# Start-up of the pipelined FFN kernel: splitting the first activation load, overlapping tile 1's first projection group with the weight-bound phase, and moving the PSUM placement and colsum step to match

A Trainium2 kernel in raw Bass, reviewed for correctness before it was run.

## The reference

~~~python
import numpy as np
import jax
import jax.numpy as jnp
def _softmax(x, axis=-1):
    return jax.nn.softmax(x, axis=axis)
def _gelu(x):
    return jax.nn.gelu(x, approximate=True)
def _silu(x):
    return jax.nn.silu(x)
def _sigmoid(x):
    return jax.nn.sigmoid(x)
def _layernorm(x, axis=-1, eps=1e-05):
    m = jnp.mean(x, axis=axis, keepdims=True)
    v = jnp.var(x, axis=axis, keepdims=True)
    return (x - m) / jnp.sqrt(v + eps)
def _scatter_add(tgt, idx, src, axis=0):
    return tgt.at[idx].add(src)
def _segment_sum(src, seg, n):
    return jax.ops.segment_sum(src, seg, n)
kernel_name = 'mk_adaln_ffn_d1_seqx_r4_e15d12'
def setup_inputs(seed: int=0):
    np.random.seed(seed)
    _w = jnp.asarray
    def _rec_inputs():
        import jax
        import jax.numpy as jnp
        _rk = jax.random.key(seed)
        x = -0.000125 + 0.9999 * jax.random.normal(jax.random.fold_in(_rk, 1), (64, 64, 1024), jnp.float32)
        _lenS = 64 - jax.random.randint(jax.random.fold_in(_rk, 7), (64,), 0, max(1, 64 // 4) + 1, jnp.int32)
        _lenS2 = 64 - jax.random.randint(jax.random.fold_in(_rk, 8), (64,), 0, max(1, 64 // 4) + 1, jnp.int32)
        cond_128 = 0.0061147 + 1.02565 * jax.random.normal(jax.random.fold_in(_rk, 11), (64, 128), jnp.float32)
        return (x, cond_128)
    x, cond_128 = _rec_inputs()
    def _L0_cond_setup():
        import jax, jax.numpy as jnp
        import numpy as np
        K = 8
        T = 1.0
        D_EMBD = 128
        IN_C = 64
        OUT_C = 64
        BS = 32
        H = 1024
        HID = 128
        key = jax.random.key(seed)
        ks = jax.random.split(key, 10)
        s = lambda fan_in: 1.0 / np.sqrt(fan_in)
        return {'x': jax.random.normal(ks[0], (BS, IN_C, H), dtype=jnp.float32), 'embedding': jax.random.normal(ks[1], (BS, D_EMBD), dtype=jnp.float32), 'W0': jax.random.normal(ks[2], (D_EMBD, HID), dtype=jnp.float32) * s(D_EMBD), 'b0': jnp.zeros((HID,), dtype=jnp.float32), 'W1': jax.random.normal(ks[3], (HID, HID), dtype=jnp.float32) * s(HID), 'b1': jnp.zeros((HID,), dtype=jnp.float32), 'W2': jax.random.normal(ks[4], (HID, K), dtype=jnp.float32) * s(HID), 'b2': jnp.zeros((K,), dtype=jnp.float32), 'weight': jax.random.normal(ks[5], (K, OUT_C, IN_C, 1), dtype=jnp.float32) * s(IN_C), 'bias_k': jax.random.normal(ks[6], (K, OUT_C), dtype=jnp.float32) * 0.1}
    _L0_cond_all = _L0_cond_setup()
    _L0_cond_in = {k: v for k, v in _L0_cond_all.items() if k in ('W0', 'b0', 'W1', 'b1', 'W2', 'b2', 'weight', 'bias_k')}
    del _L0_cond_all
    def _L0_ffn_setup():
        import jax, jax.numpy as jnp
        import numpy as np
        RANKS = (8, 16, 32, 64)
        TOPK = 1
        SCALING = 1.0 / 4
        key = jax.random.key(seed)
        ks = jax.random.split(key, 7)
        D_IN, D_OUT, MAX_R, N_RANKS = (1024, 1024, 64, len(RANKS))
        B_, S_ = (4, 512)
        return {'hidden_states': jax.random.normal(ks[0], (B_, S_, D_IN), jnp.float32), 'W': jax.random.normal(ks[1], (D_OUT, D_IN), jnp.float32) * 0.02, 'b': jax.random.normal(ks[2], (D_OUT,), jnp.float32) * 0.02, 'A': jax.random.normal(ks[3], (MAX_R, D_IN), jnp.float32) * 0.02, 'B': jnp.zeros((D_OUT, MAX_R), jnp.float32) + jax.random.normal(ks[4], (D_OUT, MAX_R), jnp.float32) * 0.02, 'gate_w': jax.random.normal(ks[5], (N_RANKS, D_IN), jnp.float32) * 0.02, 'gate_b': jax.random.normal(ks[6], (N_RANKS,), jnp.float32) * 0.02}
    _L0_ffn_all = _L0_ffn_setup()
    _L0_ffn_in = {k: v for k, v in _L0_ffn_all.items() if k in ('W', 'b', 'A', 'B', 'gate_w', 'gate_b')}
    del _L0_ffn_all
    return {'x': x, 'cond_128': cond_128, 'L0_cond_W0': _L0_cond_in['W0'], 'L0_cond_b0': _L0_cond_in['b0'], 'L0_cond_W1': _L0_cond_in['W1'], 'L0_cond_b1': _L0_cond_in['b1'], 'L0_cond_W2': _L0_cond_in['W2'], 'L0_cond_b2': _L0_cond_in['b2'], 'L0_cond_weight': _L0_cond_in['weight'], 'L0_cond_bias_k': _L0_cond_in['bias_k'], 'L0_ffn_W': _L0_ffn_in['W'], 'L0_ffn_b': _L0_ffn_in['b'], 'L0_ffn_A': _L0_ffn_in['A'], 'L0_ffn_B': _L0_ffn_in['B'], 'L0_ffn_gate_w': _L0_ffn_in['gate_w'], 'L0_ffn_gate_b': _L0_ffn_in['gate_b']}
def reference(x, cond_128, L0_cond_W0, L0_cond_b0, L0_cond_W1, L0_cond_b1, L0_cond_W2, L0_cond_b2, L0_cond_weight, L0_cond_bias_k, L0_ffn_W, L0_ffn_b, L0_ffn_A, L0_ffn_B, L0_ffn_gate_w, L0_ffn_gate_b):
    import jax
    import jax.numpy as jnp
    def _L0_cond_ref(x, embedding, W0, b0, W1, b1, W2, b2, weight, bias_k):
        import jax, jax.numpy as jnp
        import numpy as np
        K = 8
        T = 1.0
        D_EMBD = 128
        IN_C = 64
        OUT_C = 64
        BS = 32
        H = 1024
        HID = 128
        h = jax.nn.gelu(embedding @ W0 + b0, approximate=False)
        h = jax.nn.gelu(h @ W1 + b1, approximate=False)
        att = jax.nn.softmax((h @ W2 + b2) / T, axis=-1)
        agg_w = jnp.einsum('bk,koi->boi', att, weight[..., 0])
        agg_b = att @ bias_k
        out = jnp.einsum('boi,bih->boh', agg_w, x) + agg_b[:, :, None]
        return out
    def _L0_ffn_ref(hidden_states, W, b, A, B, gate_w, gate_b):
        import jax, jax.numpy as jnp
        import numpy as np
        RANKS = (8, 16, 32, 64)
        TOPK = 1
        SCALING = 1.0 / 4
        bsz, seq, d_in = hidden_states.shape
        out = jnp.einsum('bsd,od->bso', hidden_states, W) + b
        x = hidden_states.reshape(-1, d_in)
        scores = x @ gate_w.T + gate_b
        probs = jax.nn.softmax(scores, axis=-1)
        routing_weights, selected = jax.lax.top_k(probs, TOPK)
        routing_weights = routing_weights / jnp.sum(routing_weights, axis=-1, keepdims=True)
        lora_outputs = jnp.stack([x @ A[:r, :].T @ B[:, :r].T for r in RANKS], axis=1)
        sel = jnp.take_along_axis(lora_outputs, selected[:, :, None], axis=1)
        final = jnp.sum(sel * routing_weights[:, :, None], axis=1)
        return out + final.reshape(bsz, seq, -1)
    x = x + _L0_ffn_ref(_L0_cond_ref(x, cond_128, L0_cond_W0, L0_cond_b0, L0_cond_W1, L0_cond_b1, L0_cond_W2, L0_cond_b2, L0_cond_weight, L0_cond_bias_k), L0_ffn_W, L0_ffn_b, L0_ffn_A, L0_ffn_B, L0_ffn_gate_w, L0_ffn_gate_b)
    return x
_drawn_inputs = setup_inputs
def setup_inputs(seed=0):
    import zlib
    import numpy as np
    out = dict(_drawn_inputs(seed))
    spreads = {'L0_cond_b0': (0.0, 0.8), 'L0_cond_b1': (0.0, 0.483), 'L0_cond_b2': (0.0, 0.445)}
    factors = {'L0_ffn_b': 2.883, 'L0_ffn_gate_w': 3.42, 'L0_ffn_gate_b': 8.0}
    for name, (base, spread) in spreads.items():
        noise = np.random.default_rng([zlib.crc32(name.encode()), seed]).standard_normal(out[name].shape)
        drawn = base * np.exp(spread * noise) if base else spread * noise
        out[name] = jnp.asarray(drawn.astype(out[name].dtype))
    for name, factor in factors.items():
        out[name] = (out[name] * factor).astype(out[name].dtype)
    return out
~~~

## The kernel before

This version passed the check below.

~~~python
from contextlib import ExitStack
import concourse.bass as bass
from concourse import mybir
F32 = mybir.dt.float32
F32R = mybir.dt.float32r
ALU = mybir.AluOpType
ACT = mybir.ActivationFunctionType
AX_X = mybir.AxisListType.X
P = 128
BANK = 512
RANKS = (8, 16, 32, 64)
def adaln_ffn(nc, x, xt, layer0, layer12, b2, kernels, bias_k, wag, b, bt, gate_b, out):
    NB, C, H = x.shape
    O = b.shape[0]
    R = bt.shape[0]
    E = gate_b.shape[0]
    K = bias_k.shape[0]
    HID = layer0.shape[0]
    T = NB * C // P
    KC = H // P
    RE = R + E
    NCOL = O + RE
    BANKS = 3
    CB = NCOL // BANKS
    UNROLL = 4
    ROW_BH, ROW_BL = 64, 96
    ORDER = (2, 0, 1)
    assert P == 2 * C and HID == P and NB == C and UNROLL % 2 == 0
    assert layer0.shape[1] == NB + HID + 1 and layer12.shape[1] == HID + K + 1 and wag.shape[1] == NCOL
    assert NCOL % (2 * BANKS) == 0 and CB <= BANK and O > (BANKS - 1) * CB
    assert len(RANKS) == E and RANKS[-1] == R == C and T % UNROLL == 0 and T * K <= BANK // 2 and 2 * T <= P
    x_t = x.rearrange("(t b) c h -> t (b c) h", b=2)
    out_t = out.rearrange("(t b) c h -> t (b c) h", b=2)
    with ExitStack() as ctx:
        def sb(name, shape, dt=F32):
            return ctx.enter_context(nc.sbuf_tensor(name, shape, dt))
        def sem(name):
            return ctx.enter_context(nc.semaphore(name))
        xin = sb("xin", [P, UNROLL, H])
        xtin = sb("xtin", [P, UNROLL, H])
        xth = sb("xth", [P, 2, H], F32R)
        xtl = sb("xtl", [P, 2, H], F32R)
        wraw = sb("wraw", [P, KC, NCOL])
        ysum = wraw[:, 0:2, 0:H]
        wh = sb("wh", [P, KC, NCOL], F32R)
        wl = sb("wl", [P, KC, NCOL], F32R)
        bt_h = sb("bt_h", [P, O], F32R)
        bt_l = sb("bt_l", [P, O], F32R)
        zh = sb("zh", [P, 2, CB], F32R)
        zl = sb("zl", [P, 2, CB], F32R)
        ident = sb("ident", [P, P])
        wsum = sb("wsum", [P, NCOL])
        colsum = sb("colsum", [P, NCOL])
        aggb = sb("aggb", [P, T, 1])
        bias = sb("bias", [P, NCOL])
        ubias = sb("ubias", [P, 2, RE])
        kern = sb("kern", [P, C, K])
        attp = sb("attp", [P, T, K])
        prod = sb("prod", [P, C, K])
        aggw = sb("aggw", [P, C])
        bd = sb("bd", [P, 2, 2, P], F32R)
        gbias = sb("gbias", [P, RE])
        u = sb("u", [P, RE])
        pmax = sb("pmax", [P, E])
        um = sb("um", [P, R])
        usplit = sb("usplit", [P, 2 * R])
        ut_hl = sb("ut_hl", [P, P], F32R)
        ut_h1 = sb("ut_h1", [P, P], F32R)
        cw0 = sb("cw0", [P, NB + HID + 1])
        condt, w0, b0_col = cw0[:, 0:NB], cw0[:, NB:NB + HID], cw0[:, NB + HID:]
        cw12 = sb("cw12", [P, HID + K + 1])
        w1, w2, b1_col = cw12[:, 0:HID], cw12[:, HID:HID + K], cw12[:, HID + K:]
        b2r = sb("b2r", [NB, K])
        bk = sb("bk", [K, C])
        h1t = sb("h1t", [P, NB])
        h2t = sb("h2t", [P, NB])
        logit = sb("logit", [NB, K])
        expo = sb("expo", [NB, K])
        att = sb("att", [NB, K])
        sm = sb("sm", [NB, 4])
        warm = sb("warm", [1, 2])
        attt = sb("attt", [K, 2, T])
        own = sb("own", [NB, 2, T])
        attd = sb("attd", [NB, 2 * T, K])
        ones = sb("ones", [P, P])
        bt_raw = sb("bt_raw", [P, O])
        brow = sb("brow", [P, O])
        p_out = ctx.enter_context(nc.psum_tensor("p_out", [P, 2, BANKS, BANK], F32))
        p_z = ctx.enter_context(nc.psum_tensor("p_z", [P, 2, BANK], F32))
        ps_h1 = p_out[:, 0, 0, 0:NB]
        ps_h2 = p_out[:, 0, 1, 0:NB]
        ps_logit = p_out[0:NB, 0, 0, P:P + K]
        ps_attt = p_out[0:K, 0, 2, 0:NB]
        ps_aggb = p_out[:, 0, 1, P:P + T]
        ps_attp = p_out[:, 0, 0, BANK // 2:BANK // 2 + T * K]
        s_ident = sem("s_ident")
        s_clear = sem("s_clear")
        s_cond0_in = sem("s_cond0_in")
        s_cond1_in = sem("s_cond1_in")
        s_cond2_in = sem("s_cond2_in")
        s_kern_in = sem("s_kern_in")
        s_bk_in = sem("s_bk_in")
        s_w_in = [sem(f"s_w_in{i}") for i in range(KC)]
        s_lora_in = sem("s_lora_in")
        s_gate_in = sem("s_gate_in")
        s_x_in = [sem(f"s_x_in{i}") for i in range(UNROLL)]
        s_xt_in = [sem(f"s_xt_in{i}") for i in range(UNROLL)]
        s_stored = [sem(f"s_stored{i}") for i in range(2)]
        s_cond_mm = sem("s_cond_mm")
        s_gelu = sem("s_gelu")
        s_sm = sem("s_sm")
        s_exp = sem("s_exp")
        s_att = sem("s_att")
        s_attt = sem("s_attt")
        s_attd = sem("s_attd")
        s_aggb = sem("s_aggb")
        s_attp = sem("s_attp")
        s_wh = sem("s_wh")
        s_wl = sem("s_wl")
        s_wsum = sem("s_wsum")
        s_colsum_mm = sem("s_colsum_mm")
        s_colsum = sem("s_colsum")
        s_bt_hi = sem("s_bt_hi")
        s_bt_lo = sem("s_bt_lo")
        s_b_lo = sem("s_b_lo")
        s_prod = sem("s_prod")
        s_aggw = sem("s_aggw")
        s_bdh = sem("s_bdh")
        s_bdl = sem("s_bdl")
        s_xth = sem("s_xth")
        s_xtl = sem("s_xtl")
        s_z = sem("s_z")
        s_zh = sem("s_zh")
        s_zl = sem("s_zl")
        s_mix = sem("s_mix")
        s_bias = sem("s_bias")
        s_ubias = sem("s_ubias")
        s_xb = sem("s_xb")
        s_chain = sem("s_chain")
        s_um = sem("s_um")
        s_ut = sem("s_ut")
        s_utc = sem("s_utc")
        s_lora = sem("s_lora")
        s_y = sem("s_y")
        CHAIN = 4
        block = ctx.enter_context(nc.Block())
        def follows(i, j, n):
            return not isinstance(i, int) or i * UNROLL + j >= n
        def precedes(i, j):
            return not isinstance(i, int) or i * UNROLL + j + 1 < T
        def run(engine, step, first):
            for t in range(1, first):
                step(0, t)
            loops = (T - 1 - first) // UNROLL
            with engine.Fori(0, loops) as i:
                for j in range(first, first + UNROLL):
                    step(i, j)
            for t in range(first + loops * UNROLL, T):
                step(t // UNROLL, t % UNROLL)
        def banks_before(i, j, m):
            return i * BANKS * UNROLL + (BANKS * j + m)
        def ring(j, m):
            return (BANKS * j + m) % 2
        def z_place(i, j, m):
            if not follows(i, j, 1) and m > 0:
                return p_out[:, 1, m - 1, 0:CB]
            return p_z[:, ring(j, m), 0:CB]
        def u_place(i, j):
            return p_z[:, ring(j, 1) if follows(i, j, 1) else ring(1, 1), 0:P]
        def bank_columns(n):
            return slice(n * CB, min((n + 1) * CB, O))
        @block.sync
        def _(sp):
            sp.dma_start(cw0[:, :], layer0).then_inc(s_cond0_in, 16)
            sp.dma_start(xtin[:, 0, :], xt[0]).then_inc(s_xt_in[0], 16)
            for k in range(KC):
                sp.dma_start(wraw[:, k, :], wag[k * P:(k + 1) * P, :]).then_inc(s_w_in[k], 16)
                if k == 0:
                    sp.dma_start(b2r[:, :], b2.partition_broadcast(NB)).then_inc(s_cond2_in, 16)
                    sp.dma_start(bk[:, :], bias_k).then_inc(s_bk_in, 16)
                if k == 5:
                    sp.dma_start(xtin[:, 1, :], xt[1]).then_inc(s_xt_in[1], 16)
            for h in (slice(0, C), slice(C, P)):
                sp.dma_start(kern[h, :, :], kernels).then_inc(s_kern_in, 16)
            sp.wait_ge(s_clear, 2)
            sp.dma_start(gbias[:, R:RE], gate_b.partition_broadcast(P)).then_inc(s_gate_in, 16)
            for r in (ROW_BH, ROW_BL):
                sp.dma_start(brow[r:r + 1, :], b.rearrange("(a o) -> a o", a=1)).then_inc(s_lora_in, 16)
            for h in (slice(0, R), slice(R, P)):
                sp.dma_start(bt_raw[h, :], bt).then_inc(s_lora_in, 16)
            sp.dma_start(xin[:, 0, :], x_t[0]).then_inc(s_x_in[0], 16)
            for t in range(1, UNROLL):
                if t >= 2:
                    sp.dma_start(xtin[:, t, :], xt[t]).then_inc(s_xt_in[t], 16)
                sp.dma_start(xin[:, t, :], x_t[t]).then_inc(s_x_in[t], 16)
            def store(i, j):
                sp.wait_ge(s_y, i * UNROLL + (j + 1))
                sp.dma_start(out_t[i * UNROLL + j], ysum[:, j % 2, :]).then_inc(s_stored[j % 2], 16)
            with sp.Fori(0, T // UNROLL - 1) as i:
                for j in range(UNROLL):
                    sp.wait_ge(s_xtl, i * UNROLL + (j + 1))
                    sp.dma_start(xtin[:, j, :], xt[i * UNROLL + (j + UNROLL)]).then_inc(s_xt_in[j], 16)
                    store(i, j)
                    sp.dma_start(xin[:, j, :], x_t[i * UNROLL + (j + UNROLL)]).then_inc(s_x_in[j], 16)
            for j in range(UNROLL - 1):
                store(T // UNROLL - 1, j)
            for m, n in enumerate(ORDER):
                cols = bank_columns(n)
                sp.wait_ge(s_y, T + m)
                sp.dma_start(out_t[T - 1][:, cols], ysum[:, (T - 1) % 2, cols]).then_inc(s_stored[(T - 1) % 2], 16)
            sp.wait_ge(s_stored[0], 16 * T // 2)
            sp.wait_ge(s_stored[1], 16 * (T // 2 + BANKS - 1))
        @block.gpsimd
        def _(pool):
            nc.gpsimd.memset(own[:, :, :], 0.0).then_inc(s_ident, 1)
            nc.gpsimd.memset(ident[:, :], 0.0).then_inc(s_ident, 1)
            pool.wait_ge(s_ident, 2)
            nc.gpsimd.affine_select(out=own[:, :, :], in_=own[:, :, :], compare_op=ALU.not_equal, fill=1.0, base=0,
                                    pattern=[[-1, 2], [-2, T]], channel_multiplier=1).then_inc(s_ident, 1)
            nc.gpsimd.affine_select(out=ident[:, :], in_=ident[:, :], compare_op=ALU.not_equal, fill=1.0, base=0,
                                    pattern=[[-1, P]], channel_multiplier=1).then_inc(s_ident, 1)
            nc.gpsimd.memset(gbias[:, :], 0.0).then_inc(s_clear, 1)
            nc.gpsimd.memset(brow[:, :], 0.0).then_inc(s_clear, 1)
            nc.gpsimd.memset(bd[:, :, :, :].bitcast(F32), 0.0).then_inc(s_clear, 1)
            nc.gpsimd.memset(ut_h1[:, :].bitcast(F32), 1.0).then_inc(s_clear, 1)
            pool.wait_ge(s_w_in[0], 16)
            for k in range(1, KC):
                pool.wait_ge(s_w_in[k], 16)
                if k > 1:
                    pool.wait_ge(s_wsum, k - 1)
                before = wraw[:, 0, :] if k == 1 else wsum[:, :]
                nc.gpsimd.tensor_tensor(wsum[:, :], before, wraw[:, k, :], ALU.add).then_inc(s_wsum, 1)
            pool.wait_ge(s_bt_hi, 2)
            pool.wait_ge(s_wsum, KC - 1)
            nc.gpsimd.tensor_tensor(bt_l[ROW_BL:ROW_BL + 1, :], brow[ROW_BL:ROW_BL + 1, :],
                                    bt_l[ROW_BL:ROW_BL + 1, :].bitcast(F32), ALU.subtract).then_inc(s_b_lo, 1)
            def biases(i, j):
                t = i * UNROLL + j
                if follows(i, j, 1):
                    pool.wait_ge(s_xb, t)
                nc.gpsimd.tensor_tensor(bias[:, O:NCOL], colsum[:, O:NCOL], aggb[:, t, :].broadcast_to([P, RE]),
                                        ALU.mult).then_inc(s_bias, 1)
                pool.wait_ge(s_bias, 2 * i * UNROLL + (2 * j + 1))
                if follows(i, j, 2):
                    pool.wait_ge(s_um, i * UNROLL + (j - 1))
                nc.gpsimd.tensor_tensor(ubias[:, j % 2, :], bias[:, O:NCOL], gbias[:, :], ALU.add).then_inc(s_ubias, 1)
                nc.gpsimd.tensor_tensor(bias[:, 0:O], colsum[:, 0:O], aggb[:, t, :].broadcast_to([P, O]),
                                        ALU.mult).then_inc(s_bias, 1)
                pool.wait_ge(s_bias, 2 * i * UNROLL + (2 * j + 2))
                pool.wait_ge(s_x_in[j % UNROLL], i * 16 + 16 * (j // UNROLL + 1))
                xs = xin[:, j % UNROLL, :]
                nc.gpsimd.tensor_tensor(xs, xs, bias[:, 0:O], ALU.add).then_inc(s_xb, 1)
            pool.wait_ge(s_gate_in, 16)
            pool.wait_ge(s_aggb, 1)
            pool.wait_ge(s_colsum, 1)
            pool.wait_ge(s_b_lo, 1)
            biases(0, 0)
            run(pool, biases, 2)
        @block.scalar
        def _(act):
            act.wait_ge(s_sm, 1)
            nc.scalar.activation(warm[:, 1:2], warm[:, 0:1], ACT.Gelu)
            act.dma_start(cw12[:, :], layer12).then_inc(s_cond1_in, 16)
            def w_hi(k):
                act.wait_ge(s_w_in[k], 16)
                nc.scalar.activation(wh[:, k, :], wraw[:, k, :], ACT.Copy).then_inc(s_wh, 1)
            def xt_hi(i, j):
                act.wait_ge(s_xt_in[j % UNROLL], i * 16 + 16 * (j // UNROLL + 1))
                if follows(i, j, 2):
                    act.wait_ge(s_z, banks_before(i, j - 1, 0))
                nc.scalar.activation(xth[:, j % 2, :], xtin[:, j % UNROLL, :], ACT.Copy).then_inc(s_xth, 1)
            def bd_hi(i, j):
                act.wait_ge(s_aggw, i * UNROLL + (j + 1))
                if follows(i, j, 2):
                    act.wait_ge(s_mix, banks_before(i, j - 1, 0))
                nc.scalar.activation(bd[0:C, j % 2, 0, 0:C], aggw[0:C, :], ACT.Copy)
                nc.scalar.activation(bd[C:P, j % 2, 0, C:P], aggw[C:P, :], ACT.Copy).then_inc(s_bdh, 1)
            def z_hi(i, j, m):
                act.wait_ge(s_z, banks_before(i, j, m + 1))
                if follows(i, j, 1) or m >= 2:
                    act.wait_ge(s_mix, banks_before(i, j, m - 1))
                nc.scalar.activation(zh[:, ring(j, m), :], z_place(i, j, m), ACT.Copy).then_inc(s_zh, 1)
            def u_transposed(i, j):
                act.wait_ge(s_ut, i * UNROLL + (j + 1))
                if follows(i, j, 1):
                    act.wait_ge(s_lora, i * UNROLL + j)
                src = u_place(i, j)
                nc.scalar.activation(ut_hl[:, :], src, ACT.Copy)
                nc.scalar.activation(ut_h1[0:R, :], src[0:R, :], ACT.Copy).then_inc(s_utc, 1)
            act.wait_ge(s_cond0_in, 16)
            act.wait_ge(s_cond_mm, 1)
            nc.scalar.activation(h1t[:, :], ps_h1, ACT.Gelu, bias=b0_col).then_inc(s_gelu, 1)
            act.wait_ge(s_cond1_in, 16)
            act.wait_ge(s_cond_mm, 2)
            nc.scalar.activation(h2t[:, :], ps_h2, ACT.Gelu, bias=b1_col).then_inc(s_gelu, 1)
            nc.scalar.activation(warm[:, 1:2], warm[:, 0:1], ACT.Exp)
            w_hi(0)
            act.wait_ge(s_sm, 4)
            nc.scalar.activation(expo[:, :], logit[:, :], ACT.Exp, bias=sm[:, 1:2],
                                 accum_out=sm[:, 2:3]).then_inc(s_exp, 1)
            for k in range(1, 6):
                w_hi(k)
            act.wait_ge(s_xth, 1)
            xt_hi(0, 1)
            w_hi(6)
            w_hi(7)
            act.wait_ge(s_lora_in, 16 * 4)
            nc.scalar.activation(bt_h[:, :], bt_raw[:, :], ACT.Copy).then_inc(s_bt_hi, 1)
            nc.scalar.activation(bt_l[R:P, :], brow[R:P, :], ACT.Copy).then_inc(s_bt_hi, 1)
            act.wait_ge(s_clear, 4)
            bd_hi(0, 0)
            z_hi(0, 0, 0)
            z_hi(0, 0, 1)
            z_hi(0, 0, 2)
            xt_hi(0, 2)
            bd_hi(0, 1)
            def step(i, j):
                if follows(i, j, 2):
                    z_hi(i, j - 1, 2)
                    if precedes(i, j):
                        xt_hi(i, j + 1)
                        bd_hi(i, j + 1)
                z_hi(i, j, 0)
                if not follows(i, j, 2):
                    act.wait_ge(s_colsum_mm, 1)
                    nc.scalar.activation(colsum[:, :].rearrange("p (a n) -> p a n", n=CB), p_out[:, 1, :, 0:CB],
                                         ACT.Copy).then_inc(s_colsum, 1)
                    bd_hi(i, j + 1)
                z_hi(i, j, 1)
                if not follows(i, j, 2):
                    u_transposed(i, j - 1)
                u_transposed(i, j)
            run(act, step, 2)
            z_hi(0, T - 1, 2)
        @block.vector
        def _(dve):
            def w_lo(k):
                dve.wait_ge(s_wh, k + 1)
                nc.vector.tensor_tensor(wl[:, k, :], wraw[:, k, :], wh[:, k, :].bitcast(F32),
                                        ALU.subtract).then_inc(s_wl, 1)
            def xt_lo(i, j):
                dve.wait_ge(s_xth, i * UNROLL + (j + 1))
                nc.vector.tensor_tensor(xtl[:, j % 2, :], xtin[:, j % UNROLL, :], xth[:, j % 2, :].bitcast(F32),
                                        ALU.subtract).then_inc(s_xtl, 1)
            def mixing_weights(i, j):
                t = i * UNROLL + j
                nc.vector.tensor_tensor(prod[:, :, :], kern[:, :, :],
                                        attp[:, t, :].unsqueeze(1).broadcast_to([P, C, K]), ALU.mult).then_inc(s_prod, 1)
                dve.wait_ge(s_prod, t + 1)
                nc.vector.reduce_sum(aggw[:, :], prod[:, :, :], AX_X).then_inc(s_aggw, 1)
            def bd_lo(i, j):
                dve.wait_ge(s_bdh, i * UNROLL + (j + 1))
                for h in (slice(0, C), slice(C, P)):
                    last = nc.vector.tensor_tensor(bd[h, j % 2, 1, h], aggw[h, :], bd[h, j % 2, 0, h].bitcast(F32),
                                                   ALU.subtract)
                last.then_inc(s_bdl, 1)
            def z_lo(i, j, m):
                dve.wait_ge(s_zh, banks_before(i, j, m + 1))
                at = ring(j, m)
                nc.vector.tensor_tensor(zl[:, at, :], z_place(i, j, m), zh[:, at, :].bitcast(F32),
                                        ALU.subtract).then_inc(s_zl, 1)
            def residual(i, j):
                dve.wait_ge(s_lora, i * UNROLL + (j + 1))
                dve.wait_ge(s_xb, i * UNROLL + (j + 1))
                if follows(i, j, 2):
                    dve.wait_ge(s_stored[j % 2], i * 16 * (UNROLL // 2) + 16 * (j // 2))
                full = (BANKS - 1) * CB
                nc.vector.tensor_tensor(ysum[:, j % 2, 0:full].rearrange("p (a n) -> p a n", n=CB),
                                        p_out[:, j % 2, 0:BANKS - 1, 0:CB],
                                        xin[:, j % UNROLL, 0:full].rearrange("p (a n) -> p a n", n=CB), ALU.add)
                nc.vector.tensor_tensor(ysum[:, j % 2, full:O], p_out[:, j % 2, BANKS - 1, 0:O - full],
                                        xin[:, j % UNROLL, full:O], ALU.add).then_inc(s_y, 1)
            def last_residual():
                q, slot = (T - 1) % 2, (T - 1) % UNROLL
                dve.wait_ge(s_stored[q], 16 * (T // 2 - 1))
                dve.wait_ge(s_xb, T)
                for m, n in enumerate(ORDER):
                    cols = bank_columns(n)
                    dve.wait_ge(s_lora, T + m)
                    nc.vector.tensor_tensor(ysum[:, q, cols], p_out[:, q, n, 0:cols.stop - cols.start],
                                            xin[:, slot, cols], ALU.add).then_inc(s_y, 1)
            def route(i, j):
                done = i * CHAIN * UNROLL + CHAIN * j
                dve.wait_ge(s_ubias, i * UNROLL + (j + 1))
                dve.wait_ge(s_mix, banks_before(i, j, 1))
                nc.vector.tensor_tensor(u[:, :], p_out[:, j % 2, BANKS - 1, CB - RE:CB], ubias[:, j % 2, :],
                                        ALU.add).then_inc(s_chain, 1)
                dve.wait_ge(s_chain, done + 1)
                for e in range(1, E):
                    last = nc.vector.reduce_max(pmax[:, e:e + 1], u[:, R:R + e + 1], AX_X)
                last.then_inc(s_chain, 1)
                dve.wait_ge(s_chain, done + 2)
                nc.vector.tensor_copy(um[:, 0:RANKS[0]], u[:, 0:RANKS[0]])
                for e in range(1, E):
                    cols = slice(RANKS[e - 1], RANKS[e])
                    before = u[:, R:R + 1] if e == 1 else pmax[:, e - 1:e]
                    last = nc.vector.scalar_tensor_tensor(
                        out=um[:, cols], in0=before.broadcast_to([P, RANKS[e] - RANKS[e - 1]]),
                        scalar=pmax[:, E - 1:E], in1=u[:, cols], op0=ALU.is_lt, op1=ALU.mult)
                last.then_inc(s_chain, 1)
                dve.wait_ge(s_chain, done + 3)
                if follows(i, j, 1):
                    dve.wait_ge(s_ut, i * UNROLL + j)
                nc.vector.tensor_copy(usplit[:, 0:R].bitcast(F32R), um[:, :]).then_inc(s_chain, 1)
                dve.wait_ge(s_chain, done + 4)
                nc.vector.tensor_tensor(usplit[:, R:2 * R], um[:, :], usplit[:, 0:R], ALU.subtract).then_inc(s_um, 1)
            nc.vector.memset(warm[:, :], 0.0).then_inc(s_sm, 1)
            nc.vector.memset(ones[:, :], 1.0)
            dve.wait_ge(s_xt_in[0], 16)
            nc.vector.tensor_copy(xth[:, 0, :], xtin[:, 0, :]).then_inc(s_xth, 1)
            xt_lo(0, 0)
            dve.wait_ge(s_cond2_in, 16)
            dve.wait_ge(s_cond_mm, 3)
            nc.vector.tensor_tensor(logit[:, :], ps_logit, b2r[:, :], ALU.add).then_inc(s_sm, 1)
            dve.wait_ge(s_sm, 2)
            nc.vector.reduce_max(sm[:, 0:1], logit[:, :], AX_X).then_inc(s_sm, 1)
            dve.wait_ge(s_sm, 3)
            nc.vector.tensor_scalar_mul(sm[:, 1:2], sm[:, 0:1], -1.0).then_inc(s_sm, 1)
            w_lo(0)
            dve.wait_ge(s_exp, 1)
            nc.vector.reciprocal(sm[:, 3:4], sm[:, 2:3]).then_inc(s_sm, 1)
            dve.wait_ge(s_sm, 5)
            nc.vector.tensor_scalar(att[:, :], expo[:, :], sm[:, 3:4], None, ALU.mult).then_inc(s_att, 1)
            w_lo(1)
            dve.wait_ge(s_ident, 4)
            dve.wait_ge(s_att, 1)
            nc.vector.tensor_tensor(attd[:, :, :],
                                    own[:, :, :].rearrange("p d t -> p (d t)").unsqueeze(2).broadcast_to([NB, 2 * T, K]),
                                    att[:, :].unsqueeze(1).broadcast_to([NB, 2 * T, K]), ALU.mult).then_inc(s_attd, 1)
            w_lo(2)
            dve.wait_ge(s_cond_mm, 4)
            nc.vector.tensor_copy(attt[:, :, :], ps_attt.rearrange("k (t d) -> k d t", d=2)).then_inc(s_attt, 1)
            for k in range(3, 6):
                w_lo(k)
            xt_lo(0, 1)
            w_lo(6)
            dve.wait_ge(s_cond_mm, 6)
            nc.vector.tensor_copy(attp[:, :, :].rearrange("p t k -> p (t k)"), ps_attp).then_inc(s_attp, 1)
            nc.vector.tensor_copy(aggb[:, :, 0], ps_aggb).then_inc(s_aggb, 1)
            w_lo(7)
            dve.wait_ge(s_attp, 1)
            dve.wait_ge(s_kern_in, 16 * 2)
            mixing_weights(0, 0)
            bd_lo(0, 0)
            z_lo(0, 0, 0)
            z_lo(0, 0, 1)
            dve.wait_ge(s_bt_hi, 1)
            nc.vector.tensor_tensor(bt_l[0:R, :], bt_raw[0:R, :], bt_h[0:R, :].bitcast(F32),
                                    ALU.subtract).then_inc(s_bt_lo, 1)
            z_lo(0, 0, 2)
            mixing_weights(0, 1)
            bd_lo(0, 1)
            xt_lo(0, 2)
            def step(i, j):
                if follows(i, j, 2):
                    z_lo(i, j - 1, 2)
                    if precedes(i, j):
                        xt_lo(i, j + 1)
                        mixing_weights(i, j + 1)
                z_lo(i, j, 0)
                if follows(i, j, 2):
                    residual(i, j - 1)
                    if precedes(i, j):
                        bd_lo(i, j + 1)
                if not follows(i, j, 2):
                    mixing_weights(i, j + 1)
                    route(i, j - 1)
                    z_lo(i, j, 1)
                    route(i, j)
                    bd_lo(i, j + 1)
                    residual(i, j - 1)
                else:
                    route(i, j)
                    z_lo(i, j, 1)
            run(dve, step, 3)
            z_lo(0, T - 1, 2)
            last_residual()
        @block.tensor
        def _(pe):
            PASSES = ((xth, wh), (xtl, wh), (xth, wl))
            def main(i, j, m, k, passes=range(3)):
                n, q = ORDER[m], j % 2
                for p in passes:
                    a, w = PASSES[p]
                    last = nc.tensor.matmul(z_place(i, j, m), a[:, q, k * P:(k + 1) * P],
                                            w[:, k, n * CB:(n + 1) * CB],
                                            start=k == 0 and p == 0, stop=k == KC - 1 and p == 2)
                if k == KC - 1 and passes[-1] == 2:
                    last.then_inc(s_z, 1)
            def mix(i, j, m):
                q, at = j % 2, ring(j, m)
                pe.wait_ge(s_zl, banks_before(i, j, m + 1))
                if m == 0:
                    pe.wait_ge(s_bdl, i * UNROLL + (j + 1))
                    if follows(i, j, 2):
                        pe.wait_ge(s_y, i * UNROLL + (j - 1))
                o = p_out[:, q, ORDER[m], 0:CB]
                nc.tensor.matmul(o, bd[:, q, 0, :], zh[:, at, :], start=True, stop=False)
                nc.tensor.matmul(o, bd[:, q, 1, :], zh[:, at, :], start=False, stop=False)
                nc.tensor.matmul(o, bd[:, q, 0, :], zl[:, at, :], start=False, stop=True).then_inc(s_mix, 1)
            def transpose_u(i, j):
                pe.wait_ge(s_um, i * UNROLL + (j + 1))
                nc.tensor.transpose(u_place(i, j), usplit[:, :], ident[:, :]).then_inc(s_ut, 1)
            def lora(i, j, bank_range=ORDER):
                pe.wait_ge(s_utc, i * UNROLL + (j + 1))
                for n in bank_range:
                    cols = bank_columns(n)
                    o = p_out[:, j % 2, n, 0:cols.stop - cols.start]
                    nc.tensor.matmul(o, ut_hl[:, :], bt_h[:, cols], start=False, stop=False, skip_group_check=True)
                    last = nc.tensor.matmul(o, ut_h1[:, :], bt_l[:, cols], start=False, stop=True,
                                            skip_group_check=True)
                last.then_inc(s_lora, 1)
            pe.wait_ge(s_cond0_in, 16)
            nc.tensor.matmul(ps_h1, w0, condt, start=True, stop=True).then_inc(s_cond_mm, 1)
            pe.wait_ge(s_gelu, 1)
            pe.wait_ge(s_cond1_in, 16)
            nc.tensor.matmul(ps_h2, w1, h1t[:, :], start=True, stop=True).then_inc(s_cond_mm, 1)
            pe.wait_ge(s_gelu, 2)
            nc.tensor.matmul(ps_logit, h2t[:, :], w2, start=True, stop=True).then_inc(s_cond_mm, 1)
            for k in range(KC):
                pe.wait_ge(s_wh, k + 1)
                if k == 0:
                    pe.wait_ge(s_xtl, 1)
                for m in range(BANKS):
                    main(0, 0, m, k, (0, 1))
                pe.wait_ge(s_wl, k + 1)
                for m in range(BANKS):
                    main(0, 0, m, k, (2,))
                if k == 1:
                    pe.wait_ge(s_ident, 4)
                    pe.wait_ge(s_att, 1)
                    nc.tensor.transpose(ps_attt, att[:, :], ident[0:NB, 0:NB]).then_inc(s_cond_mm, 1)
                if k == 4:
                    pe.wait_ge(s_attt, 1)
                    pe.wait_ge(s_bk_in, 16)
                    for d in range(2):
                        last = nc.tensor.matmul(ps_aggb[d * C:(d + 1) * C, :], bk[:, :], attt[:, d, :],
                                                start=True, stop=True)
                    last.then_inc(s_cond_mm, 1)
                    pe.wait_ge(s_attd, 1)
                    for d in range(2):
                        last = nc.tensor.matmul(ps_attp[d * C:(d + 1) * C, :], ones[0:NB, 0:C],
                                                attd[:, d * T:(d + 1) * T, :].rearrange("b t k -> b (t k)"),
                                                start=True, stop=True)
                    last.then_inc(s_cond_mm, 1)
            pe.wait_ge(s_attp, 1)
            pe.wait_ge(s_aggb, 1)
            def step(i, j):
                first = not follows(i, j, 2)
                pe.wait_ge(s_xtl, i * UNROLL + (j + 1))
                for m in range(BANKS):
                    if m > 0 or not first:
                        pe.wait_ge(s_zl, banks_before(i, j, m - 1))
                    if m == 0 and not first:
                        pe.wait_ge(s_utc, i * UNROLL + j)
                    for k in range(KC):
                        main(i, j, m, k)
                        if first and m == 0 and k in (3, 5, 7):
                            mix(0, 0, (k - 3) // 2)
                        if first and m == 0 and k == 7:
                            pe.wait_ge(s_wsum, KC - 1)
                            for n in range(BANKS):
                                last = nc.tensor.matmul(p_out[:, 1, n, 0:CB], ones[:, :], wsum[:, n * CB:(n + 1) * CB],
                                                        start=True, stop=True)
                            last.then_inc(s_colsum_mm, 1)
                        if not first and m == 0 and k == 3:
                            mix(i, j - 1, 2)
                        if not first and m == 0 and k == 5:
                            lora(i, j - 1)
                        if first and m == 1 and k == 7:
                            pe.wait_ge(s_colsum, 1)
                            mix(i, j, 0)
                        if not first and m == 1 and k == 3:
                            mix(i, j, 0)
                        if m == 2 and k == 3:
                            mix(i, j, 1)
                        if first and m == 2 and k == 4:
                            transpose_u(i, j - 1)
                        if first and m == 2 and k == 6:
                            pe.wait_ge(s_bt_lo, 1)
                            pe.wait_ge(s_b_lo, 1)
                            lora(i, j - 1)
                        if m == 2 and k == (6 if first else 4):
                            transpose_u(i, j)
            run(pe, step, 2)
            lora(0, T - 1, ORDER[0:1])
            lora(0, T - 1, ORDER[1:2])
            mix(0, T - 1, 2)
            lora(0, T - 1, ORDER[2:3])
def kernel(**inputs):
    import numpy as np
    import concourse.bacc as bacc
    from concourse.bass_utils import run_bass_kernel_spmd
    layer = {name: inputs[f"L0_cond_{name}"] for name in ("W0", "b0", "W1", "b1", "W2", "b2", "weight", "bias_k")}
    ffn = {name: inputs[f"L0_ffn_{name}"] for name in ("W", "b", "A", "B", "gate_w", "gate_b")}
    shape = inputs["x"].shape
    tiles, chunks = shape[0] * shape[1] // P, shape[2] // P
    laid_out = {
        "x": inputs["x"],
        "xt": np.transpose(np.reshape(inputs["x"], (tiles, P, chunks, P)), (0, 3, 2, 1)).reshape(tiles, P, shape[2]),
        "layer0": np.concatenate([inputs["cond_128"].T, layer["W0"], layer["b0"][:, None]], axis=1),
        "layer12": np.concatenate([layer["W1"], layer["W2"], layer["b1"][:, None]], axis=1),
        "b2": layer["b2"],
        "kernels": np.transpose(layer["weight"][..., 0], (2, 1, 0)),
        "bias_k": layer["bias_k"],
        "wag": np.concatenate([ffn["W"].T, ffn["A"].T, ffn["gate_w"].T], axis=1),
        "b": ffn["b"],
        "bt": ffn["B"].T,
        "gate_b": ffn["gate_b"],
    }
    nc = bacc.Bacc("TRN2", target_bir_lowering=False, num_devices=1)
    arrays, args = {}, []
    for name, a in laid_out.items():
        a = np.ascontiguousarray(a)
        arrays[f"in_{name}"] = a
        args.append(nc.dram_tensor(f"in_{name}", a.shape, mybir.dt.from_np(a.dtype), kind="ExternalInput").ap())
    args.append(nc.dram_tensor("out_0", shape, F32, kind="ExternalOutput").ap())
    adaln_ffn(nc, *args)
    result = run_bass_kernel_spmd(nc, [arrays], core_ids=[0])
    return result.results[0]["out_0"]
~~~

## The change

The change shortens the start of the kernel, where TensorE waits for weights to arrive and be split into high and low parts. The first activation tile is loaded and split in two pieces, so the first two contraction chunks can start before the rest arrives. All three of tile 0's projection groups now sit in the second half of `p_out`. That leaves both `p_z` banks to tile 1, whose first group is interleaved with tile 0's chunks 3 to 7. Tile 1's other two groups, the mixes and the column sums are then written out explicitly, and the steady-state step loses its first-trip special cases.

~~~diff
--- before.py
+++ after.py
@@ -23,8 +23,9 @@
     BANKS = 3
     CB = NCOL // BANKS
     UNROLL = 4
     ROW_BH, ROW_BL = 64, 96
+    FIRST = 2
     ORDER = (2, 0, 1)
     assert P == 2 * C and HID == P and NB == C and UNROLL % 2 == 0
     assert layer0.shape[1] == NB + HID + 1 and layer12.shape[1] == HID + K + 1 and wag.shape[1] == NCOL
     assert NCOL % (2 * BANKS) == 0 and CB <= BANK and O > (BANKS - 1) * CB
@@ -104,8 +105,9 @@
         s_lora_in = sem("s_lora_in")
         s_gate_in = sem("s_gate_in")
         s_x_in = [sem(f"s_x_in{i}") for i in range(UNROLL)]
         s_xt_in = [sem(f"s_xt_in{i}") for i in range(UNROLL)]
+        s_xt_first_in = sem("s_xt_first_in")
         s_stored = [sem(f"s_stored{i}") for i in range(2)]
         s_cond_mm = sem("s_cond_mm")
         s_gelu = sem("s_gelu")
         s_sm = sem("s_sm")
@@ -126,8 +128,9 @@
         s_prod = sem("s_prod")
         s_aggw = sem("s_aggw")
         s_bdh = sem("s_bdh")
         s_bdl = sem("s_bdl")
+        s_xt_first = sem("s_xt_first")
         s_xth = sem("s_xth")
         s_xtl = sem("s_xtl")
         s_z = sem("s_z")
         s_zh = sem("s_zh")
@@ -147,10 +150,10 @@
         def follows(i, j, n):
             return not isinstance(i, int) or i * UNROLL + j >= n
         def precedes(i, j):
             return not isinstance(i, int) or i * UNROLL + j + 1 < T
-        def run(engine, step, first):
-            for t in range(1, first):
+        def run(engine, step, first, begin=1):
+            for t in range(begin, first):
                 step(0, t)
             loops = (T - 1 - first) // UNROLL
             with engine.Fori(0, loops) as i:
                 for j in range(first, first + UNROLL):
@@ -161,25 +164,24 @@
             return i * BANKS * UNROLL + (BANKS * j + m)
         def ring(j, m):
             return (BANKS * j + m) % 2
         def z_place(i, j, m):
-            if not follows(i, j, 1) and m > 0:
-                return p_out[:, 1, m - 1, 0:CB]
-            return p_z[:, ring(j, m), 0:CB]
+            return p_z[:, ring(j, m), 0:CB] if follows(i, j, 1) else p_out[:, 1, m, 0:CB]
         def u_place(i, j):
             return p_z[:, ring(j, 1) if follows(i, j, 1) else ring(1, 1), 0:P]
         def bank_columns(n):
             return slice(n * CB, min((n + 1) * CB, O))
         @block.sync
         def _(sp):
             sp.dma_start(cw0[:, :], layer0).then_inc(s_cond0_in, 16)
-            sp.dma_start(xtin[:, 0, :], xt[0]).then_inc(s_xt_in[0], 16)
+            sp.dma_start(xtin[:, 0, 0:FIRST * P], xt[0][:, 0:FIRST * P]).then_inc(s_xt_first_in, 16)
             for k in range(KC):
                 sp.dma_start(wraw[:, k, :], wag[k * P:(k + 1) * P, :]).then_inc(s_w_in[k], 16)
                 if k == 0:
+                    sp.dma_start(xtin[:, 0, FIRST * P:], xt[0][:, FIRST * P:]).then_inc(s_xt_in[0], 16)
                     sp.dma_start(b2r[:, :], b2.partition_broadcast(NB)).then_inc(s_cond2_in, 16)
                     sp.dma_start(bk[:, :], bias_k).then_inc(s_bk_in, 16)
-                if k == 5:
+                if k == 2:
                     sp.dma_start(xtin[:, 1, :], xt[1]).then_inc(s_xt_in[1], 16)
             for h in (slice(0, C), slice(C, P)):
                 sp.dma_start(kern[h, :, :], kernels).then_inc(s_kern_in, 16)
             sp.wait_ge(s_clear, 2)
@@ -292,44 +294,46 @@
             nc.scalar.activation(h1t[:, :], ps_h1, ACT.Gelu, bias=b0_col).then_inc(s_gelu, 1)
             act.wait_ge(s_cond1_in, 16)
             act.wait_ge(s_cond_mm, 2)
             nc.scalar.activation(h2t[:, :], ps_h2, ACT.Gelu, bias=b1_col).then_inc(s_gelu, 1)
+            w_hi(0)
             nc.scalar.activation(warm[:, 1:2], warm[:, 0:1], ACT.Exp)
-            w_hi(0)
             act.wait_ge(s_sm, 4)
             nc.scalar.activation(expo[:, :], logit[:, :], ACT.Exp, bias=sm[:, 1:2],
                                  accum_out=sm[:, 2:3]).then_inc(s_exp, 1)
-            for k in range(1, 6):
+            for k in range(1, 3):
                 w_hi(k)
             act.wait_ge(s_xth, 1)
             xt_hi(0, 1)
-            w_hi(6)
-            w_hi(7)
+            for k in range(3, KC):
+                w_hi(k)
             act.wait_ge(s_lora_in, 16 * 4)
             nc.scalar.activation(bt_h[:, :], bt_raw[:, :], ACT.Copy).then_inc(s_bt_hi, 1)
             nc.scalar.activation(bt_l[R:P, :], brow[R:P, :], ACT.Copy).then_inc(s_bt_hi, 1)
             act.wait_ge(s_clear, 4)
             bd_hi(0, 0)
             z_hi(0, 0, 0)
             z_hi(0, 0, 1)
             z_hi(0, 0, 2)
+            z_hi(0, 1, 0)
             xt_hi(0, 2)
             bd_hi(0, 1)
             def step(i, j):
-                if follows(i, j, 2):
-                    z_hi(i, j - 1, 2)
-                    if precedes(i, j):
-                        xt_hi(i, j + 1)
-                        bd_hi(i, j + 1)
-                z_hi(i, j, 0)
                 if not follows(i, j, 2):
                     act.wait_ge(s_colsum_mm, 1)
                     nc.scalar.activation(colsum[:, :].rearrange("p (a n) -> p a n", n=CB), p_out[:, 1, :, 0:CB],
                                          ACT.Copy).then_inc(s_colsum, 1)
                     bd_hi(i, j + 1)
+                    z_hi(i, j, 1)
+                    u_transposed(i, j - 1)
+                    u_transposed(i, j)
+                    return
+                z_hi(i, j - 1, 2)
+                if precedes(i, j):
+                    xt_hi(i, j + 1)
+                    bd_hi(i, j + 1)
+                z_hi(i, j, 0)
                 z_hi(i, j, 1)
-                if not follows(i, j, 2):
-                    u_transposed(i, j - 1)
                 u_transposed(i, j)
             run(act, step, 2)
             z_hi(0, T - 1, 2)
         @block.vector
@@ -405,19 +409,28 @@
                 dve.wait_ge(s_chain, done + 4)
                 nc.vector.tensor_tensor(usplit[:, R:2 * R], um[:, :], usplit[:, 0:R], ALU.subtract).then_inc(s_um, 1)
             nc.vector.memset(warm[:, :], 0.0).then_inc(s_sm, 1)
             nc.vector.memset(ones[:, :], 1.0)
-            dve.wait_ge(s_xt_in[0], 16)
-            nc.vector.tensor_copy(xth[:, 0, :], xtin[:, 0, :]).then_inc(s_xth, 1)
-            xt_lo(0, 0)
+            first = slice(0, FIRST * P)
+            dve.wait_ge(s_xt_first_in, 16)
+            nc.vector.tensor_copy(xth[:, 0, first], xtin[:, 0, first]).then_inc(s_xt_first, 1)
+            dve.wait_ge(s_xt_first, 1)
+            nc.vector.tensor_tensor(xtl[:, 0, first], xtin[:, 0, first], xth[:, 0, first].bitcast(F32),
+                                    ALU.subtract).then_inc(s_xt_first, 1)
             dve.wait_ge(s_cond2_in, 16)
             dve.wait_ge(s_cond_mm, 3)
             nc.vector.tensor_tensor(logit[:, :], ps_logit, b2r[:, :], ALU.add).then_inc(s_sm, 1)
             dve.wait_ge(s_sm, 2)
             nc.vector.reduce_max(sm[:, 0:1], logit[:, :], AX_X).then_inc(s_sm, 1)
             dve.wait_ge(s_sm, 3)
             nc.vector.tensor_scalar_mul(sm[:, 1:2], sm[:, 0:1], -1.0).then_inc(s_sm, 1)
             w_lo(0)
+            others = slice(FIRST * P, H)
+            dve.wait_ge(s_xt_in[0], 16)
+            nc.vector.tensor_copy(xth[:, 0, others], xtin[:, 0, others]).then_inc(s_xth, 1)
+            dve.wait_ge(s_xth, 1)
+            nc.vector.tensor_tensor(xtl[:, 0, others], xtin[:, 0, others], xth[:, 0, others].bitcast(F32),
+                                    ALU.subtract).then_inc(s_xtl, 1)
             dve.wait_ge(s_exp, 1)
             nc.vector.reciprocal(sm[:, 3:4], sm[:, 2:3]).then_inc(s_sm, 1)
             dve.wait_ge(s_sm, 5)
             nc.vector.tensor_scalar(att[:, :], expo[:, :], sm[:, 3:4], None, ALU.mult).then_inc(s_att, 1)
@@ -429,12 +442,11 @@
                                     att[:, :].unsqueeze(1).broadcast_to([NB, 2 * T, K]), ALU.mult).then_inc(s_attd, 1)
             w_lo(2)
             dve.wait_ge(s_cond_mm, 4)
             nc.vector.tensor_copy(attt[:, :, :], ps_attt.rearrange("k (t d) -> k d t", d=2)).then_inc(s_attt, 1)
-            for k in range(3, 6):
+            xt_lo(0, 1)
+            for k in range(3, 7):
                 w_lo(k)
-            xt_lo(0, 1)
-            w_lo(6)
             dve.wait_ge(s_cond_mm, 6)
             nc.vector.tensor_copy(attp[:, :, :].rearrange("p t k -> p (t k)"), ps_attp).then_inc(s_attp, 1)
             nc.vector.tensor_copy(aggb[:, :, 0], ps_aggb).then_inc(s_aggb, 1)
             w_lo(7)
@@ -443,36 +455,35 @@
             mixing_weights(0, 0)
             bd_lo(0, 0)
             z_lo(0, 0, 0)
             z_lo(0, 0, 1)
+            z_lo(0, 0, 2)
+            z_lo(0, 1, 0)
+            mixing_weights(0, 1)
             dve.wait_ge(s_bt_hi, 1)
             nc.vector.tensor_tensor(bt_l[0:R, :], bt_raw[0:R, :], bt_h[0:R, :].bitcast(F32),
                                     ALU.subtract).then_inc(s_bt_lo, 1)
-            z_lo(0, 0, 2)
-            mixing_weights(0, 1)
             bd_lo(0, 1)
             xt_lo(0, 2)
             def step(i, j):
-                if follows(i, j, 2):
-                    z_lo(i, j - 1, 2)
-                    if precedes(i, j):
-                        xt_lo(i, j + 1)
-                        mixing_weights(i, j + 1)
-                z_lo(i, j, 0)
-                if follows(i, j, 2):
-                    residual(i, j - 1)
-                    if precedes(i, j):
-                        bd_lo(i, j + 1)
                 if not follows(i, j, 2):
                     mixing_weights(i, j + 1)
                     route(i, j - 1)
                     z_lo(i, j, 1)
                     route(i, j)
                     bd_lo(i, j + 1)
                     residual(i, j - 1)
-                else:
-                    route(i, j)
-                    z_lo(i, j, 1)
+                    return
+                z_lo(i, j - 1, 2)
+                if precedes(i, j):
+                    xt_lo(i, j + 1)
+                    mixing_weights(i, j + 1)
+                z_lo(i, j, 0)
+                residual(i, j - 1)
+                if precedes(i, j):
+                    bd_lo(i, j + 1)
+                route(i, j)
+                z_lo(i, j, 1)
             run(dve, step, 3)
             z_lo(0, T - 1, 2)
             last_residual()
         @block.tensor
@@ -516,17 +527,24 @@
             pe.wait_ge(s_cond1_in, 16)
             nc.tensor.matmul(ps_h2, w1, h1t[:, :], start=True, stop=True).then_inc(s_cond_mm, 1)
             pe.wait_ge(s_gelu, 2)
             nc.tensor.matmul(ps_logit, h2t[:, :], w2, start=True, stop=True).then_inc(s_cond_mm, 1)
+            early = {3: (0,), 4: (1, 2), 5: (3, 4), 6: (5, 6), 7: (7,)}
             for k in range(KC):
                 pe.wait_ge(s_wh, k + 1)
                 if k == 0:
+                    pe.wait_ge(s_xt_first, 2)
+                if k == FIRST:
                     pe.wait_ge(s_xtl, 1)
                 for m in range(BANKS):
                     main(0, 0, m, k, (0, 1))
                 pe.wait_ge(s_wl, k + 1)
                 for m in range(BANKS):
                     main(0, 0, m, k, (2,))
+                if k == 3:
+                    pe.wait_ge(s_xtl, 2)
+                for c in early.get(k, ()):
+                    main(0, 1, 0, c)
                 if k == 1:
                     pe.wait_ge(s_ident, 4)
                     pe.wait_ge(s_att, 1)
                     nc.tensor.transpose(ps_attt, att[:, :], ident[0:NB, 0:NB]).then_inc(s_cond_mm, 1)
@@ -544,46 +562,48 @@
                                                 start=True, stop=True)
                     last.then_inc(s_cond_mm, 1)
             pe.wait_ge(s_attp, 1)
             pe.wait_ge(s_aggb, 1)
+            for k in range(KC):
+                main(0, 1, 1, k)
+                if k in (3, 5, 7):
+                    mix(0, 0, (k - 3) // 2)
+                if k == 4:
+                    pe.wait_ge(s_zl, BANKS)
+                    pe.wait_ge(s_wsum, KC - 1)
+                    for n in range(BANKS):
+                        last = nc.tensor.matmul(p_out[:, 1, n, 0:CB], ones[:, :], wsum[:, n * CB:(n + 1) * CB],
+                                                start=True, stop=True)
+                    last.then_inc(s_colsum_mm, 1)
+            pe.wait_ge(s_zl, BANKS + 1)
+            for k in range(KC):
+                main(0, 1, 2, k)
+                if k == 1:
+                    pe.wait_ge(s_colsum, 1)
+                    mix(0, 1, 0)
+                if k == 3:
+                    mix(0, 1, 1)
+                if k == 4:
+                    transpose_u(0, 0)
+                if k == 6:
+                    pe.wait_ge(s_bt_lo, 1)
+                    pe.wait_ge(s_b_lo, 1)
+                    lora(0, 0)
+                    transpose_u(0, 1)
             def step(i, j):
-                first = not follows(i, j, 2)
                 pe.wait_ge(s_xtl, i * UNROLL + (j + 1))
+                pe.wait_ge(s_utc, i * UNROLL + j)
                 for m in range(BANKS):
-                    if m > 0 or not first:
-                        pe.wait_ge(s_zl, banks_before(i, j, m - 1))
-                    if m == 0 and not first:
-                        pe.wait_ge(s_utc, i * UNROLL + j)
+                    pe.wait_ge(s_zl, banks_before(i, j, m - 1))
                     for k in range(KC):
                         main(i, j, m, k)
-                        if first and m == 0 and k in (3, 5, 7):
-                            mix(0, 0, (k - 3) // 2)
-                        if first and m == 0 and k == 7:
-                            pe.wait_ge(s_wsum, KC - 1)
-                            for n in range(BANKS):
-                                last = nc.tensor.matmul(p_out[:, 1, n, 0:CB], ones[:, :], wsum[:, n * CB:(n + 1) * CB],
-                                                        start=True, stop=True)
-                            last.then_inc(s_colsum_mm, 1)
-                        if not first and m == 0 and k == 3:
-                            mix(i, j - 1, 2)
-                        if not first and m == 0 and k == 5:
+                        if k == 3:
+                            mix(*((i, j - 1, 2) if m == 0 else (i, j, m - 1)))
+                        if m == 0 and k == 5:
                             lora(i, j - 1)
-                        if first and m == 1 and k == 7:
-                            pe.wait_ge(s_colsum, 1)
-                            mix(i, j, 0)
-                        if not first and m == 1 and k == 3:
-                            mix(i, j, 0)
-                        if m == 2 and k == 3:
-                            mix(i, j, 1)
-                        if first and m == 2 and k == 4:
-                            transpose_u(i, j - 1)
-                        if first and m == 2 and k == 6:
-                            pe.wait_ge(s_bt_lo, 1)
-                            pe.wait_ge(s_b_lo, 1)
-                            lora(i, j - 1)
-                        if m == 2 and k == (6 if first else 4):
+                        if m == 2 and k == 4:
                             transpose_u(i, j)
-            run(pe, step, 2)
+            run(pe, step, 2, 2)
             lora(0, T - 1, ORDER[0:1])
             lora(0, T - 1, ORDER[1:2])
             mix(0, T - 1, 2)
             lora(0, T - 1, ORDER[2:3])
~~~

## The check

The check is the build for the chip, then a run in the instruction-level simulator with its race detector on. The run must end, and the outputs must be finite and agree with the reference within bounds. The ways it can end:

A. it passes
B. a data race: two accesses to the same memory (SBUF, PSUM or DRAM) that nothing orders, a PSUM bank conflict among them
C. a semaphore race: a wait that different increments can meet, or an increment or clear that is not ordered with a wait and can change what the wait sees
D. deadlock or hang: instructions wait on each other for ever, whether the build finds the cycle, the simulator stops, or the run times out
E. NaN or inf turns up in an output or on the way
F. wrong values: finite, but they differ from the reference by more than the check allows
G. a read of memory that was never written or still holds another tile's data, or an access out of bounds
H. the build refuses the kernel: no space, an operand or instruction that the hardware rules do not allow, or a check of the builder such as low-precision accumulation
I. the chip stops the program with an error

## The review, before the run

Numbers used: T=32, KC=8, CB=364, UNROLL=4, FIRST=2. `p_out` fills six banks and `p_z` two. `ring(1,0..2)` is 1, 0, 1.

**PSUM placement (highest risk).**
- Tile 0 now writes `p_out[:, 1, 0..2]`. The conditioning results all sit in `p_out[:, 0]`, so they do not meet.
- Tile 1 group 0 goes to `p_z[:, 1]` and group 1 to `p_z[:, 0]`. Both are first uses, so no wait is owed.
- The interleaved open groups each own a bank. By the Trainium skill's PSUM page, a start clears flags only in its own 2 KiB bank, so no partial sum is lost.
- The colsum matmuls overwrite tile 0's z banks. `pe.wait_ge(s_zl, BANKS)` orders them after `z_lo(0,0,2)`, and every `z_lo` follows its `z_hi` through `s_zh`.
- `main(0, 1, 2, k)` reuses `p_z[:, 1]` after `pe.wait_ge(s_zl, BANKS + 1)`, which means `z_lo(0,1,0)` is done.
- `mix(0, 1, 0)` overwrites a colsum bank after `pe.wait_ge(s_colsum, 1)`.
- `transpose_u(0, 0)` writes `p_z[:, 0]` after `mix(0, 1, 1)` has waited for `s_zl` 5, so z(0,1,1) has been read.
- `transpose_u(0, 1)` reuses that bank after `lora(0, 0)` waited for `s_utc` 1. Tile 2 group 0 reuses it after `s_utc` 2.
- The mixes into `p_out[:, 0]` follow the waits on `s_attt`, `s_attp` and `s_aggb`.

**Counter order.**
- `s_z` counts tile 0 as 1 to 3, then tile 1 as 4, 5, 6. `main(0, 1, 0, 7)` comes after tile 0's last pass at k=7.
- `z_hi` and `z_lo` now handle (0,1,0) before the step, and the first-step branch no longer repeats it. `s_zh` and `s_zl` therefore still equal `banks_before`.
- `s_mix` runs (0,0,0..2), then (0,1,0..2).
- `run(pe, step, 2, 2)` skips tile 1, then runs 7 trips of j=2..5 and tiles 30 and 31. The simplified step keeps the old order of mixes, lora and transpose.

**Split first load.**
- `s_xt_first_in` and `s_xt_in[0]` each take one 16, so tile 4's wait for 32 on `s_xt_in[0]` is still right.
- Chunks 0 and 1 use columns 0:256, behind `s_xt_first` 2. Chunk 2 waits for `s_xtl` 1.
- Both DVE subtracts wait for their own copy.
- `s_xth` goes to 1 by DVE only. ACT waits for that before adding 2.
- SP refills `xtin[:, 0, :]` after `s_xtl` 1, which follows both halves' reads on DVE.

**Early tile 1 chunks.**
- The chunk used never exceeds k (3:0, 4:1–2, up to 7:7), so `wh` and `wl` are ready.
- `s_xtl` 2 covers both `xth[:, 1]` and `xtl[:, 1]`.

**Deadlock (the doubtful place).** The least trusted spot is the `s_zl` 3 wait at k=4 of `main(0, 1, 1, k)`.
- It needs `z_hi(0,0,2)`, which needs `s_mix` 1. `mix(0,0,0)` is issued at k=3, one chunk earlier.
- `z_hi(0,1,0)` needs `s_mix` 2, which comes at k=5. DVE has `z_lo(0,0,2)` before `z_lo(0,1,0)`, so the k=4 wait is met first.
- `mix(0,1,0)` needs `s_bdl` 2. ACT's `bd_hi(0, 1)` precedes its colsum copy, and DVE's `mixing_weights(0, 1)` precedes `bd_lo(0, 1)`.
- `route(0,1)` needs `s_mix` 4 and `s_ut` 1. The transpose at k=4 needs only `route(0,0)` and `z_lo(0,1,1)`, both earlier on DVE.
- In the weight phase, ACT reaches `w_hi(3)` after `xt_hi(0, 1)`, which needs only `s_xth` 1 and a load. DVE's `xt_lo(0, 1)` before `w_lo(3)` needs only `s_xth` 2. The `s_cond_mm` 6 wait comes after `w_lo(6)`, while PE raises 6 at k=4, needing `s_wl` only up to 5.

**Other reuse.**
- `zh` and `zl` slots are guarded by `s_mix` 1, 2 and 3 in `z_hi`.
- `xth[:, 0]` for tile 2 waits for `s_z` 3.
- `bd[:, 0]` for tile 2 waits for `s_mix` 3.
- `aggw` is overwritten only after `bd_lo` has waited for `s_bdh`.
- `ysum` over `wraw` starts after `s_xb`, which follows Pool's sums.

**Build and numerics.** Only two semaphores are added and no memory. Apart from Pool's memsets of `bd` and `ut_h1`, the F32R operands are still written by rounding copies or subtracts. The arithmetic is the same three passes in the same k order.

Chances: A 90%, B 3%, C 1%, D 3%, E 0.5%, F 1%, G 0.5%, H 0.7%, I 0.3%.

Forecast: A

## The result

The version passed the check.

## Which parts matter

Each of these was run through the same check:

- the change without its part at lines 165 to 297 (from `if not follows(i, j, 1) and m > 0:`) of the kernel before: deadlocked ("DeadlockException: Deadlock detected! / simulate(): machine quiescent with 46 timeline(s) still parked — deadlock: /   core 0 I-1051: parked on DeviceAcquire { device: Engine { engine: PE, component: WAIT_STAGE }, role: OTHER, parts: DeviceParts { mask: 65535, mode: 0 } }")
- the change without its part at lines 329 to 436 (from `z_hi(i, j, 1)`) of the kernel before: deadlocked ("DeadlockException: Deadlock detected! / simulate(): machine quiescent with 53 timeline(s) still parked — deadlock: /   core 0 I-1854: parked on SemWait { wait: SyncWait { sync_type: semaphore, id: 164, ant_name: Some("s_y"), wait_mode: sem_ge_reg, wait_value: None, wait_reg: Some("SP_tmp_87") }, receive_overhead_ns: 0 }")
- the change without its part at lines 520 to 585 (from `for k in range(KC):`) of the kernel before: passed the check

## Why

The pass covers the whole change. The three runs with a part left out settle less than they seem to.

**Split first load.** SP raises `s_xt_first_in` for columns 0:256, and DVE waits for it with `dve.wait_ge(s_xt_first_in, 16)`. DVE raises `s_xt_first` to 2 with the copy and then the subtract. In the chunk loop PE waits `pe.wait_ge(s_xt_first, 2)` at k=0 and `s_xtl` 1 at `k == FIRST`. Two runs broke this handshake.
- Without lines 165 to 297, SP loads tile 0 whole and nothing raises `s_xt_first_in`. DVE stops at that wait, which is early in its code. PE reaches k=0 after the three conditioning matmuls and needs `s_xt_first` 2, which DVE would raise only after its wait. The message names only a PE wait stage, which fits.
- Without lines 329 to 436, DVE does the old whole copy and raises `s_xtl`, but nothing raises `s_xt_first`. PE stops at k=0. SP passes its wait for `s_xtl` 1 and parks in `store` on `s_y`, the wait the message names. The holder is PE, far upstream of any `s_y`.

Both runs stop at this handshake, so they say nothing about placement or the later order.

**Tile 0's placement.** `z_place` puts tile 0 in `p_out[:, 1, m]`, so both `p_z` banks are free for tile 1. Group 0 takes `p_z[:, 1]` and group 1 takes `p_z[:, 0]`. `main(0, 1, 1, k)` starts with no `s_zl` wait, and it needs none because `p_z[:, 0]` was never used before. With the old placement, tile 0's group 0 would sit there, and nothing would order its readers before the overwrite (not run).

**Colsum over tile 0's banks.** The matmuls at k=4 overwrite `p_out[:, 1, 0..2]`. `pe.wait_ge(s_zl, BANKS)` means `z_lo(0,0,2)` is done, and it waited for `s_zh` 3, so both readers have finished. In the kernel before, colsum followed `mix(0, 0, 2)`, whose own wait gave the same value. Here colsum comes before that mix, so the explicit wait carries the order. Dropping it would leave the overwrite of banks 1 and 2 unordered, since `mix(0, 0, 0)` has waited for `s_zl` 1 alone (not run).

**No cycle at that wait.** In PE order, `mix(0, 0, 0)` at k=3 precedes the `s_zl` 3 wait at k=4. `z_hi(0,0,2)` needs `s_mix` 1, which that mix raises. A wait placed before k=3 would hold PE on `z_lo(0,0,2)` while ACT held on the mix behind it (not run). `z_hi(0,1,0)` needs `s_mix` 2 from k=5. The wait for `s_zl` 4 comes only after the whole group 1 loop, so it is met too.

**Reuse of `p_z[:, 0]`.** `mix(0, 1, 1)` waits for `s_zl` 5 before `transpose_u(0, 0)` writes the bank. `lora(0, 0)` waits for `s_utc` 1 before `transpose_u(0, 1)` overwrites it. Tile 2 waits for `s_utc` 2.

**Early chunks.** The table `early` never names a chunk above k. Each k has waited for `s_wl` k+1, and k=3 waits for `s_xtl` 2.

**The third run.** Without lines 520 to 585 PE keeps its old schedule, and the check passes. The old wait for `s_xtl` 1 at k=0 covers both halves, because DVE finishes the first half before the second. The new placement and the new ACT and DVE orders therefore pass the check under the old PE order as well. The PE part is not needed for that pass. Of the runs, the full version's pass alone supports its new PE waits as a whole, and no run removes one of them while keeping the rest of the new PE schedule.

## On a chip

No chip run is shown. The Trainium skill's PSUM page says that two engines on one bank and quadrant at once raise an error on the chip, and here the kernel's semaphore waits, of which those quoted above are a part, have to keep them apart. Whether the earlier start saves time is also not shown.

## The review in hindsight

The forecast of a pass was right. Two steps decided it. One found that colsum overwrites tile 0's banks and that `pe.wait_ge(s_zl, BANKS)` orders it after their readers. The other placed that wait against `mix(0,0,0)` in PE order and followed `z_hi(0,0,2)` back to `s_mix` 1.

The review also traced the split load's counters: `s_xt_first` 2 for the first chunks and `s_xtl` 1 from chunk 2. The two deadlocking runs both stop at that handshake, broken from the SP side and from the DVE side.

The place it trusted least, the k=4 wait, was not tested on its own by any run, so that argument rests on code order and on the full version's pass. No real flaw shows. It did not ask whether the other engines' new order would still work with the old PE schedule, which the third run answers, but the forecast did not need it.

## What to carry to other kernels

When a load is split and gets semaphores of its own, check that the raiser and every waiter changed together: both runs that left out a raiser of this handshake while its waiter stayed deadlocked. A hang report may name a wait far downstream, as `s_y` does here, so walk back in code order to the first semaphore that nothing raises, or to a cycle of waits. When a part is left out and the check still passes, take it as evidence that the rest passes that check without the part, and not as a test of the waits inside it.
